# A change to a kernel

A Trainium2 kernel in Tile for eight cores. Each change is traced through the code before it is run; then its result is given, and at the end why.

## The inputs

From the reference program:

~~~python
kernel_name = 'mk_recurrent_d1_jaxref_r8_d59457'
~~~

The reference program's inputs, by name, type and shape, before any split over the cores:

~~~text
L0_attn_x: bfloat16 [4, 1024, 256]
L0_attn_l_q1: bfloat16 [8]
L0_attn_l_k1: bfloat16 [8]
L0_attn_l_q2: bfloat16 [8]
L0_attn_l_k2: bfloat16 [8]
L0_attn_wq: bfloat16 [512, 256]
L0_attn_wk: bfloat16 [512, 256]
L0_attn_wv: bfloat16 [256, 256]
L0_attn_wo: bfloat16 [256, 256]
L0_ffn_router_weight: bfloat16 [8, 256]
L0_ffn_router_bias: bfloat16 [8]
L0_ffn_gate_up_proj: bfloat16 [8, 256, 512]
L0_ffn_gate_up_proj_bias: bfloat16 [8, 512]
L0_ffn_down_proj: bfloat16 [8, 256, 256]
L0_ffn_down_proj_bias: bfloat16 [8, 256]
~~~

## The kernel

This version passes the check below. Lines that stand in the diff are not repeated here, as marked.

~~~python
import math
from contextlib import ExitStack
import ml_dtypes
import numpy as np
import concourse.bass as bass
import concourse.tile as tile
from concourse import mybir
from concourse.kernels.custom_comms.mesh import tile_mesh_allgather_device
BF = mybir.dt.bfloat16
F16 = mybir.dt.float16
F32 = mybir.dt.float32
I32 = mybir.dt.int32
ALU = mybir.AluOpType
AF = mybir.ActivationFunctionType
AX = mybir.AxisListType
L_INIT = 0.8 - 0.6 * math.exp(-0.3)
SCALE = 1.0 / math.sqrt(32.0)
T7 = math.tanh(0.851 * 7.0)
RSQRT_MAGIC = 0x5F3759DF
Y_LO, Y_HI = 1e-29, 1e32
def input_shard_spec():
    return {"L0_attn_x": (("core_a", "core_b"), None, None)}
def _consts():
    ident = np.eye(128, dtype=np.float32)
    tris, nats, natf = [], [], []
    for par in (0, 1):
        kg = np.arange(128)
        qg = 2 * np.arange(64) + par
        vis = kg[:, None] <= qg[None, :]
        tris.append(np.concatenate([vis, vis], 1).astype(np.float32))
        nats.append(np.concatenate([np.where(vis.T, 0.0, -1e30)] * 2, 0).astype(np.float32))
        vf = np.arange(256)[None, :] <= (2 * np.arange(128) + par)[:, None]
        natf.append(np.where(vf, 0.0, -1e30).astype(np.float32))
    return ident, np.stack(tris), np.stack(nats), np.stack(natf)
def _rsqrt(nc, pool, y, v, shape, tag, iters):
    a = pool.tile(shape, F32, name=f"{tag}_a", tag=f"{tag}_a")
    nc.vector.tensor_scalar(y.bitcast(I32), v.bitcast(I32), -0.5, float(RSQRT_MAGIC), ALU.mult, ALU.add)
    for _ in range(iters):
        nc.vector.scalar_tensor_tensor(a[:], y, -0.5, y, ALU.mult, ALU.mult)
        nc.vector.tensor_tensor(a[:], a[:], v, ALU.mult)
        nc.vector.scalar_tensor_tensor(y, a[:], 1.5, y, ALU.add, ALU.mult)
def kernel(tc, ins, outs):
    nc = tc.nc
    V, A, G, PE, SP = nc.vector, nc.scalar, nc.gpsimd, nc.tensor, nc.sync
    ident_np, tri_np, nat_np, natf_np = _consts()
    bf = ml_dtypes.bfloat16
    c_ident = nc.inline_tensor(ident_np.astype(bf), name="c_ident")
    c_tri = nc.inline_tensor(tri_np.astype(bf), name="c_tri")
    c_nat = nc.inline_tensor(nat_np.astype(bf), name="c_nat")
    c_natf = nc.inline_tensor(natf_np.astype(bf), name="c_natf")
    x_in = ins["L0_attn_x"]
    out = outs[0]
    with ExitStack() as es:
        cp = es.enter_context(tc.tile_pool(name="cp", bufs=1))
        wk = es.enter_context(tc.tile_pool(name="wk", bufs=2))
        ps_sc = es.enter_context(tc.tile_pool(name="ps_sc", bufs=2, space=bass.MemoryType.PSUM))
        ps_1 = es.enter_context(tc.tile_pool(name="ps_1", bufs=1, space=bass.MemoryType.PSUM))
        dp = es.enter_context(tc.tile_pool(name="dp", bufs=1, space=bass.MemoryType.DRAM))
        def sc_tile():
            return ps_sc.tile([128, 2, 512], F32, name="sc", tag="sc")
        junk = cp.tile([128, 512], BF, name="junk")
        V.memset(junk[:], 0.0)
        jk = cp.tile([128, 1], F32, name="jk")
        V.memset(jk[:], 1.0)
        eps = cp.tile([128, 1], F32, name="eps")
        V.memset(eps[:], 1e-5)
        A.activation(jk[:], jk[:], AF.Sqrt)
        def warm(n):
# ... lines 69 to 75 stand in the diff
            SP.dma_start(xs[:, 2 * i:2 * i + 2], xv[:, 2 * i:2 * i + 2])
        ident = cp.tile([128, 128], BF, name="ident")
        A.dma_start(ident[:], c_ident[:, :])
        wq_n = cp.tile([128, 4, 256], BF, name="wq_n")
        wk_n = cp.tile([128, 4, 256], BF, name="wk_n")
        wv_n = cp.tile([128, 2, 256], BF, name="wv_n")
        wo_n = cp.tile([128, 2, 256], BF, name="wo_n")
        A.dma_start(wq_n[:], ins["L0_attn_wq"].rearrange("(t p) d -> p t d", p=128))
        A.dma_start(wk_n[:], ins["L0_attn_wk"].rearrange("(t p) d -> p t d", p=128))
        A.dma_start(wv_n[:], ins["L0_attn_wv"].rearrange("(t p) d -> p t d", p=128))
        par = SP.partition_id() & 1
        parv = V.partition_id() & 1
        nat = cp.tile([128, 128], BF, name="nat")
        tri = cp.tile([128, 128], BF, name="tri")
        SP.dma_start(nat[:], c_nat[bass.ds(par, 1)].rearrange("o p c -> (o p) c"))
        SP.dma_start(tri[:], c_tri[bass.ds(par, 1)].rearrange("o p c -> (o p) c"))
        rw_n = cp.tile([8, 256], BF, name="rw_n")
        SP.dma_start(rw_n[:], ins["L0_ffn_router_weight"][:, :])
        rb = cp.tile([8, 1], BF, name="rb")
        SP.dma_start(rb[:], ins["L0_ffn_router_bias"][:].unsqueeze(1))
        gu_in, dn_in = ins["L0_ffn_gate_up_proj"], ins["L0_ffn_down_proj"]
        gw = cp.tile([128, 8, 2, 512], BF, name="gw", tag="big")
        gb = cp.tile([128, 8, 512], BF, name="gb")
        dw = cp.tile([128, 8, 2, 256], BF, name="dw")
        gwm = cp.tile([128, 8, 2, 512], F16, name="gwm")
        gub = cp.tile([8, 512], BF, name="gub")
        gu16 = cp.tile([8, 512], F16, name="gu16")
        SP.dma_start(gub[:], ins["L0_ffn_gate_up_proj_bias"][:, :])
        gud = dp.tile([8, 512], F16, name="gud")
        G.tensor_copy(gu16[:, 0:512:2], gub[:, 0:512:2])
        G.tensor_scalar(gu16[:, 1:512:2], gub[:, 1:512:2], 1.0, None, ALU.add)
        SP.dma_start(gud[:], gu16[:])
        for e0 in (0, 2, 4, 6):
            es_ = slice(e0, e0 + 2)
            SP.dma_start(gb[:, es_], gu_in[e0:e0 + 2, 127, :].unsqueeze(0).to_broadcast([128, 2, 512]))
            SP.dma_start(gw[:, es_], gu_in[e0:e0 + 2].rearrange("e (h p) c -> p e h c", p=128))
            if e0 == 0:
                SP.dma_start(gwm[127:128, :, 0, :], gud[:].unsqueeze(0))
            SP.dma_start(dw[:, es_], dn_in[e0:e0 + 2].rearrange("e (h p) c -> p e h c", p=128))
            if e0 == 0:
                dnb = cp.tile([8, 256], BF, name="dnb")
                SP.dma_start(dnb[:], ins["L0_ffn_down_proj_bias"][:, :])
                lv = cp.tile([128, 4, 8], BF, name="lv")
                for i, n in enumerate(["L0_attn_l_q1", "L0_attn_l_k1", "L0_attn_l_q2", "L0_attn_l_k2"]):
                    SP.dma_start(lv[:, i], ins[n][:].partition_broadcast(128))
            if e0 == 2:
                SP.dma_start(wo_n[:], ins["L0_attn_wo"].rearrange("(t p) d -> p t d", p=128))
        xo = cp.tile([128, 4, 256], BF, name="xo")
        SP.dma_start(xo[:], x_in[0].rearrange("(m p two) d -> two p m d", m=4, two=2)[bass.ds(par, 1)].rearrange("o p m d -> (o p) m d"))
        natf = cp.tile([128, 256], BF, name="natf")
        SP.dma_start(natf[:], c_natf[bass.ds(par, 1)].rearrange("o p c -> (o p) c"))
        id16 = cp.tile([128, 128], F16, name="id16")
        G.tensor_copy(id16[:], ident[:])
        P0 = cp.tile([128, 16, 256], BF, name="P0")
        vv = cp.tile([128, 8, 8, 33], F16, name="vv")
        G.memset(vv[:, :, :, 32:33], 1.0)
        onesc = cp.tile([128, 128], F32, name="onesc")
        G.memset(onesc[:], -1.6 * SCALE / (128.0 * 8.0))
# ... lines 134 to 151 stand in the diff
        ve = cp.tile([128, 8], F32, name="ve")
        xn = cp.tile([128, 8, 256], F16, name="xn")
        xnT = cp.tile([128, 2, 8, 128], F16, name="xnT")
        xoT = cp.tile([128, 2, 512], F16, name="xoT")
        xoM = cp.tile([128, 2, 512], F16, name="xoM")
# ... lines 157 to 230 stand in the diff
            pb = psb[:].bitcast(BF).rearrange("p a b -> p (a b)").rearrange("p (g c q) -> p g c q", g=16, c=2)
            for r in range(4):
                for u in range(2):
                    PE.transpose(pb[:, 2 * r + u].rearrange("p c q -> p (c q)"), pn[:, r, u, :], ident[:])
            for c in range(2):
                V.tensor_copy(P0[:, :, 128:192].rearrange("p (u c r) q -> p c r u q", u=2, c=2)[:, c], pb[:, 0:8, c, :].rearrange("p (r u) q -> p r u q", u=2))
        def moe_weights(e, eng):
            for h, n in ((0, 127), (1, 128)):
                eng.tensor_tensor(gwm[0:n, e, h], gw[0:n, e, h], gb[0:n, e], ALU.subtract)
        gate = cp.tile([128, 4, 256], F16, name="gate")
        W = cp.tile([128, 8, 512], F16, name="W")
        wT = cp.tile([8, 512], F16, name="wT")
        dnb2 = cp.tile([8, 256], BF, name="dnb2")
        rwT = cp.tile([128, 2, 8], F16, name="rwT")
        wd = dp.tile([8, 512], F16, name="wd")
        def router_weights():
            rwm = cp.tile([8, 256], F16, name="rwm")
            rwf = cp.tile([8, 1], F32, name="rwf")
            G.tensor_copy(rwf[:], rw_n[:, 127:128])
            G.tensor_scalar(rwm[:], rw_n[:], rwf[:], None, ALU.subtract)
            G.tensor_copy(rwm[:, 127:128], rb[:])
            psr = ps_1.tile([128, 512], F32, name="psU", tag="psU")
            prv = psr[:].bitcast(F16)
            for h in range(2):
# ... lines 255 to 292 stand in the diff
            for dst, off in ((G_, 0), (U_, 1)):
                for m in range(2):
                    cols = bass.ds(256 * m + off, 128, 2)
                    for h in range(2):
                        PE.matmul(dst[:, m, :], gwm[:, e, h, cols], xoM[:, h, 256 * c:256 * c + 256], start=h == 0, stop=h == 1)
            th = wk.tile([128, 2, 256], F16, name="th")
            A.activation(th[:], G_[:], AF.Tanh, scale=0.851)
            V.tensor_scalar(th[:], th[:], T7, 1.0, ALU.min, ALU.add)
            gl = wk.tile([128, 2, 256], F16, name="gl")
            V.scalar_tensor_tensor(gl[:], G_[:], 7.0, th[:], ALU.min, ALU.mult)
            uc = wk.tile([128, 2, 256], F16, name="uc")
            V.tensor_scalar(uc[:], U_[:], 8.0, -6.0, ALU.min, ALU.max)
            uw = wk.tile([128, 2, 256], F16, name="uw")
# ... lines 306 to 314 stand in the diff
            th = wk.tile([128, 2, 256], F32, name="sth")
# ... lines 316 to 328 stand in the diff
            Pr[m] = [cp.tile([128, 2, 256 * (m + 1)], BF, name=f"P{m}_{i}") for i in range(NR)]
            for tl in Pr[m]:
                G.memset(tl[:, :, 0:64], 0.0)
        cnt = {1: 0, 2: 0, 3: 0}
        def pair_scores(m, pr):
            t, r0 = pr // 2, 2 * (pr % 2)
            if m == 0:
                P = P0[:, 2 * pr:2 * pr + 2, :]
            else:
                P = Pr[m][cnt[m] % NR]
                cnt[m] += 1
                P = P[:]
            order = [2 * m + 1, 2 * m] + list(range(2 * m))
            nb = (len(order) + 3) // 4
            for b in range(nb):
                blk = order[4 * b:4 * b + 4]
                ps = sc_tile()
                for i, j in enumerate(blk):
                    for r2 in range(2):
                        r = r0 + r2
                        lo = 64 if (j == 2 * m + 1 or m == 0) else 0
                        PE.matmul(ps[:, r2, 128 * i + lo:128 * i + 128], kT[32 * r:32 * r + 32, t, 128 * j:128 * j + 128],
                                  qT[32 * r:32 * r + 32, t, 128 * m + lo:128 * m + 128], start=True, stop=True, tile_position=(32 * r, 0))
                if m == 0:
                    A.activation(P.rearrange("p r (b x) -> p r b x", b=2)[:, :, :, 64:128], ps[:, :, 0:256].rearrange("p r (b x) -> p r b x", b=2)[:, :, :, 64:128], AF.Exp, bias=cb[:], scale=SCALE)
                    V.tensor_tensor(P[:, :, 64:128], P[:, :, 64:128], tri[:, 0:64].unsqueeze(1).to_broadcast([128, 2, 64]), ALU.mult)
                else:
                    lo = 64 if b == 0 else 0
                    n = 128 * len(blk)
                    A.activation(P[:, :, 512 * b + lo:512 * b + n], ps[:, :, lo:n], AF.Exp, bias=cb[:], scale=SCALE)
                    if b == 0:
                        V.tensor_tensor(P[:, :, 64:192], P[:, :, 64:192], tri[:].unsqueeze(1).to_broadcast([128, 2, 128]), ALU.mult)
            return P, order
        def pair_av(av, P, order, pr):
            for r2 in range(2):
                hv = (2 * pr + r2) % 8
                for i, j in enumerate(order):
                    PE.matmul(av[:, hv, :], P[:, r2, 128 * i:128 * i + 128], vv[:, j, hv, :], start=i == 0, stop=i == len(order) - 1)
# ... lines 367 to 373 stand in the diff
            le = cp.tile([128, 2], F32, name="le")
            V.tensor_tensor(lp[:], lv[:, 0:4:2], lv[:, 1:4:2], ALU.mult)
# ... lines 376 to 382 stand in the diff
            V.reciprocal(rs[:], Y[:, m, half])
            if half == 0:
                om = wk.tile([128, 8, 32], F32, name="om")
                V.tensor_tensor(om[:], av[:, :, 0:32], rs[:].unsqueeze(2).to_broadcast([128, 8, 32]), ALU.mult)
            else:
                V.tensor_scalar(rs[:], rs[:], nlam[:], None, ALU.mult)
                o2 = wk.tile([128, 8, 32], F32, name="o2")
                V.tensor_tensor(o2[:], av[:, :, 0:32], rs[:].unsqueeze(2).to_broadcast([128, 8, 32]), ALU.mult)
                V.tensor_tensor(om[:], om[:], o2[:], ALU.add)
            return om
        def attn_out(m, om):
            sq = wk.tile([128, 64, 4], F32, name="sq")
            omf = om[:].rearrange("p h d -> p (h d)")
            G.tensor_tensor(sq[:].rearrange("p g k -> p (g k)"), omf, omf, ALU.mult)
            ms = wk.tile([128, 64], F32, name="ms")
            V.tensor_reduce(ms[:], sq[:], AX.X, ALU.add)
            V.tensor_scalar(ms[:], ms[:], 0.25, 1e-6, ALU.mult, ALU.add)
            rr = wk.tile([128, 64], F32, name="rr")
            _rsqrt(nc, wk, rr[:], ms[:], [128, 64], "rms", 2)
            on = wk.tile([128, 64, 4], F16, name="on")
            V.tensor_tensor(on[:], omf.rearrange("p (g k) -> p g k", k=4), rr[:].unsqueeze(2).to_broadcast([128, 64, 4]), ALU.mult)
            pst = ps_1.tile([128, 8, 33], F32, name="psA", tag="psA")
            ptv = pst[:].rearrange("p a b -> p (a b)").bitcast(F16)
            onf = on[:].rearrange("p g k -> p (g k)")
            for h in range(2):
                PE.transpose(ptv[:, 128 * h:128 * h + 128], onf[:, 128 * h:128 * h + 128], id16[:])
            oT = wk.tile([128, 2, 128], F16, name="oT")
            V.tensor_copy(oT[:].rearrange("p a b -> p (a b)"), ptv[:, 0:256])
# ... lines 411 to 429 stand in the diff
            for half in range(2):
                av = ps_1.tile([128, 8, 33], F32, name="psA", tag="psA")
                for hv in range(8):
                    g = 8 * half + hv
                    t, r = g // 4, g % 4
                    ps = sc_tile()
                    pf = ps[:].rearrange("p a b -> p (a b)")
                    for j in range(nb):
                        PE.matmul(pf[:, 128 * j:128 * j + 128], qT[32 * r:32 * r + 32, t, 128 * m:128 * m + 128],
                                  kT[32 * r:32 * r + 32, t, 128 * j:128 * j + 128], start=True, stop=True, tile_position=(32 * r, 0))
                    fs = sm[:].rearrange("p a b c -> p (a b c)")
                    if m:
                        V.tensor_copy(fs[:, 0:256 * m], pf[:, 0:256 * m])
                    V.tensor_tensor(fs[:, 256 * m:256 * m + 256], pf[:, 256 * m:256 * m + 256], natf[:], ALU.add)
                    fm = wk.tile([128, 1], F32, name="fm")
                    V.tensor_reduce(fm[:], fs[:, 0:128 * nb], AX.X, ALU.max)
                    V.tensor_scalar(fs[:, 0:128 * nb], fs[:, 0:128 * nb], fm[:], None, ALU.subtract)
                    fp = pn[:].rearrange("p a b c -> p (a b c)")
                    A.activation(fp[:, 0:128 * nb], fs[:, 0:128 * nb], AF.Exp, scale=SCALE)
                    pst = sc_tile()
                    ptb = pst[:].bitcast(BF).rearrange("p a b -> p (a b)")
                    for j in range(nb):
                        PE.transpose(ptb[:, 128 * j:128 * j + 128], fp[:, 128 * j:128 * j + 128], ident[:])
                    ft = Pr[3][0][:, 0, :]
                    V.tensor_copy(ft[:, 0:128 * nb], ptb[:, 0:128 * nb])
                    for j in range(nb):
                        PE.matmul(av[:, hv, :], ft[:, 128 * j:128 * j + 128], vv[:, j, hv, :], start=j == 0, stop=j == nb - 1)
                om = half_out(m, half, av, om)
            attn_out(m, om)
        send = cp.tile([128, 4, 256], BF, name="send")
        every = cp.tile([128, 4, 8, 256], BF, name="every", tag="big")
        ov = out.rearrange("b (m p two) d -> m p b two d", m=4, two=2)
        def finish(ms):
            ms_ = slice(ms[0], ms[-1] + 1)
            for m in ms:
                tmp = wk.tile([128, 256], F16, name="tmp")
                V.tensor_tensor(tmp[:], satt[:, m], gate[:, m], ALU.mult)
                V.tensor_tensor(send[:, m, :], tmp[:], xo[:, m, :], ALU.add)
            with tc.collective(replica_groups=[list(range(8))], shared_outs=[every[:, m] for m in ms], sems=len(ms)) as cc:
                for i, m in enumerate(ms):
                    cc.remote_dma_broadcast_einops(every[:, m], send[:, m], remote_sem=cc.sems[i], repeat="R p f -> S p R f")
                for i, m in enumerate(ms):
                    cc.wait_inc(cc.sems[i], 16, acquire=[every[:, m]])
            for m in ms:
                SP.dma_start(ov[m], every[:, m].rearrange("p (b two) d -> p b two d", two=2))
        def guard(ms):
            n = len(ms)
            ok = wk.tile([128, 16 * n], F32, name="ok")
            okn = wk.tile([128, 1], F32, name="okn")
            flag = wk.tile([1, 1], I32, name="flag")
            Yf = Y[:, ms[0]:ms[-1] + 1].rearrange("p m u h -> p (m u h)")
            V.tensor_scalar(ok[:], Yf, Y_LO, None, ALU.is_ge)
            V.scalar_tensor_tensor(ok[:], Yf, Y_HI, ok[:], ALU.is_le, ALU.mult)
            V.tensor_reduce(okn[:], ok[:], AX.X, ALU.add)
            psf = ps_1.tile([128, 8, 33], F32, name="psA", tag="psA")
            PE.matmul(psf[0:1, 0, 0:1], okn[:], ones[:, 0:1], start=True, stop=True)
            V.tensor_copy(flag[:], psf[0:1, 0, 0:1])
            cnt_ok = nc.values_load(flag[0:1, 0:1], min_val=0, max_val=2048 * n)
            with tc.If(cnt_ok < 2048 * n, preferred_fallthrough_block=False):
                for m in ms:
                    attn_tile_exact(m)
        moe = moe_gen()
        state = {"w": 0.0, "r": 0}
        def advance(w, per, off, top):
            state["w"] += w
# ... lines 495 to 528 stand in the diff
        finish((2, 3))
~~~

## The check

Each version is built for the chip and then run in the instruction-level simulator with its race detector on. The run must end, and the outputs must be finite and agree with the reference within bounds. A version can fail by a data race, a semaphore race, a deadlock, NaN or inf, wrong values, a read of memory that it has not written, or a refusal by the build. The simulator fills memory that was never written with NaN and refuses most reads of bytes that still belong to an earlier tile. Tile gives a tile its slot at its first write; tiles of one tag take their slots in the order in which the code first writes them, while other ready work may be reordered; a deadlock over slots is found when the kernel is built.

## Change 1, to the kernel above

~~~diff
--- before.py
+++ after.py
@@ -69,7 +69,6 @@
             ps = ps_1.tile([128, 512], F32, name="psA", tag="psA")
             for _ in range(n):
                 PE.matmul(ps[:], junk[:, 0:128], junk[:], start=True, stop=True)
-        warm(8)
         xv = x_in[0].rearrange("(j p) d -> p j d", p=128)
         xs = cp.tile([128, 8, 256], BF, name="xs")
         for i in range(4):
@@ -134,18 +133,16 @@
         ones = cp.tile([128, 128], F32, name="ones")
         G.memset(ones[:], 1.0)
         G.memset(P0[:, :, 0:64], 0.0)
-        def transpose_weight(src, nt, name, scale=None):
-            dst = cp.tile([128, 2, nt * 128], F16 if scale else BF, name=name)
-            for h in range(2):
-                ps = sc_tile()
-                pv = ps[:].bitcast(BF).rearrange("p a b -> p (a b)")
-                for t in range(nt):
-                    PE.transpose(pv[:, t * 128:(t + 1) * 128], src[:, t, h * 128:(h + 1) * 128], ident[:])
-                A.activation(dst[:, h, :], pv[:, 0:nt * 128], AF.Copy, scale=scale or 1.0)
-            return dst
-        wqT = transpose_weight(wq_n, 4, "wqT")
-        wkT = transpose_weight(wk_n, 4, "wkT")
-        wvT = transpose_weight(wv_n, 2, "wvT")
+        def weight_to_psum(src, nt, h):
+            ps = sc_tile()
+            pv = ps[:].bitcast(BF).rearrange("p a b -> p (a b)")
+            for t in range(nt):
+                PE.transpose(pv[:, t * 128:(t + 1) * 128], src[:, t, h * 128:(h + 1) * 128], ident[:])
+            return pv
+        wqT = cp.tile([128, 2, 512], BF, name="wqT")
+        wkT = cp.tile([128, 2, 512], BF, name="wkT")
+        wvT = cp.tile([128, 2, 256], BF, name="wvT")
+        woT = cp.tile([128, 2, 256], F16, name="woT")
         st = cp.tile([128, 8, 6], F32, name="st")
         mv = cp.tile([128, 8, 2], F32, name="mv")
         rstd = cp.tile([128, 8], F32, name="rstd")
@@ -157,74 +154,126 @@
         G.memset(xoM[96:128, 0, :], 1.0)
         kT = cp.tile([128, 4, 1024], F16, name="kT")
         qT = cp.tile([128, 4, 512], F16, name="qT")
-        def ln_half(half):
-            js = range(4 * half, 4 * half + 4)
-            sl = slice(4 * half, 4 * half + 4)
-            hs = slice(512 * half, 512 * half + 512)
-            os_ = slice(256 * half, 256 * half + 256)
+        def stats(*js):
             for j in js:
                 V.bn_stats(st[:, j], xs[:, j])
+        def aggr(*js):
             for j in js:
                 V.bn_aggr(mv[:, j], st[:, j])
+        def std(half):
+            sl = slice(4 * half, 4 * half + 4)
             A.activation(ve[:, sl], mv[:, sl, 1], AF.Sqrt, bias=eps[:])
-            V.reciprocal(rstd[:, sl], ve[:, sl])
+        def normalize(*js):
             for j in js:
                 V.tensor_scalar(xn[:, j], xs[:, j], mv[:, j, 0:1], rstd[:, j:j + 1], ALU.subtract, ALU.mult)
-            ps = sc_tile()
+        def xn_to_psum(half, ps):
             pv = ps[:].bitcast(F16).rearrange("p a b -> p (a b)").rearrange("p (h c) -> p h c", h=2)
-            for h in range(2):
-                for jj, j in enumerate(js):
-                    PE.transpose(pv[:, h, jj * 128:(jj + 1) * 128], xn[:, j, h * 128:(h + 1) * 128], id16[:])
-                V.tensor_copy(xoT[:, h, os_], pv[:, h, bass.ds(parv, 256, 2)])
-                A.copy(xnT[:, h, sl, :], pv[:, h, 0:512].rearrange("p (j c) -> p j c", j=4))
-        def proj_half(half):
-            hs = slice(512 * half, 512 * half + 512)
-            os_ = slice(256 * half, 256 * half + 256)
-            psq = [ps_1.tile([128, 2, 256], F32, name=n, tag=n) for n in ("psG", "psU")]
-            for t in (0, 2, 1, 3):
+            for jj in range(4):
                 for h in range(2):
-                    PE.matmul(psq[t % 2][:, t // 2, :], wqT[:, h, t * 128:(t + 1) * 128], xoT[:, h, os_], start=h == 0, stop=h == 1)
+                    PE.transpose(pv[:, h, jj * 128:(jj + 1) * 128], xn[:, 4 * half + jj, h * 128:(h + 1) * 128], id16[:])
+            return pv
+        def one_bank(n):
+            return ps_1.tile([128, 2, 256], F32, name=n, tag=n)
+        mx = cp.tile([128, 4, 2], F32, name="mx")
+        mxs = cp.tile([128, 1], F32, name="mxs")
+        sm = cp.tile([128, 4, 2, 128], F32, name="sm")
+        pn = cp.tile([128, 4, 2, 128], BF, name="pn")
+        cb = cp.tile([128, 1], F32, name="cb")
+        ET = mybir.EngineType
+        with tc.manual_schedule(engines={ET.PE, ET.Activation, ET.DVE}):
+            warm(8)
+            stats(0, 1, 2, 3)
+            aggr(0, 1, 2, 3)
+            std(0)
+            pwq = [weight_to_psum(wq_n, 4, h) for h in range(2)]
+            for h in range(2):
+                A.copy(wqT[:, h, :], pwq[h][:, 0:512])
+            stats(4)
+            V.reciprocal(rstd[:, 0:4], ve[:, 0:4])
+            normalize(0, 1, 2, 3)
+            warm(2)
+            pwk = [weight_to_psum(wk_n, 4, h) for h in range(2)]
+            for h in range(2):
+                A.copy(wkT[:, h, :], pwk[h][:, 0:512])
+            stats(5, 6)
+            pv = xn_to_psum(0, one_bank("psY"))
+            pwv = [weight_to_psum(wv_n, 2, h) for h in range(2)]
+            for h in range(2):
+                V.tensor_copy(xoT[:, h, 0:256], pv[:, h, bass.ds(parv, 256, 2)])
+                A.copy(xnT[:, h, 0:4, :], pv[:, h, 0:512].rearrange("p (j c) -> p j c", j=4))
+            stats(7)
+            aggr(4, 5, 6, 7)
+            std(1)
+            for h in range(2):
+                A.copy(wvT[:, h, :], pwv[h][:, 0:256])
+            A.activation(jk[:], jk[:], AF.Exp)
+            psq = [one_bank(n) for n in ("psG", "psU")]
+            for i in range(2):
+                for t in (i, i + 2):
+                    for h in range(2):
+                        PE.matmul(psq[i][:, t // 2, :], wqT[:, h, t * 128:(t + 1) * 128], xoT[:, h, 0:256], start=h == 0, stop=h == 1)
+            V.reciprocal(rstd[:, 4:8], ve[:, 4:8])
+            normalize(4, 5)
+            psk = []
             for i in range(2):
                 ps = sc_tile()
+                psk.append(ps)
                 for t2 in range(2):
                     t = i + 2 * t2
                     for h in range(2):
-                        PE.matmul(ps[:, t2, :], wkT[:, h, t * 128:(t + 1) * 128], xnT[:, h, 4 * half:4 * half + 4, :], start=h == 0, stop=h == 1)
-                V.tensor_copy(qT[:, i::2, os_], psq[i][:])
-                A.copy(kT[:, i::2, hs], ps[:])
-        def proj_v(half):
-            ps = sc_tile()
+                        PE.matmul(ps[:, t2, :], wkT[:, h, t * 128:(t + 1) * 128], xnT[:, h, 0:4, :], start=h == 0, stop=h == 1)
+                V.tensor_copy(qT[:, i::2, 0:256], psq[i][:])
+            A.copy(kT[:, 0::2, 0:512], psk[0][:])
+            V.tensor_copy(kT[:, 1::2, 0:128], psk[1][:, :, 0:128])
+            A.copy(kT[:, 1::2, 128:512], psk[1][:, :, 128:512])
+            pse = []
+            for r in range(4):
+                n = ("psA", "psY", "psG", "psU")[r]
+                ps = one_bank(n)
+                pse.append(ps)
+                PE.matmul(ps[:, 0], ident[:], nat[:].unsqueeze(1).to_broadcast([128, 2, 128]), start=True, stop=False)
+            for u in range(2):
+                for c in range(2):
+                    t = 2 * u + c
+                    for r in range(4):
+                        PE.matmul(pse[r][64 * c:64 * c + 64, 0, 128 * u:128 * u + 128], qT[32 * r:32 * r + 32, t, 0:64], kT[32 * r:32 * r + 32, t, 0:128], start=False, stop=u == 1, tile_position=(32 * r, 64 * c))
+            psv = sc_tile()
             for jj in range(4):
                 for h in range(2):
-                    PE.matmul(ps[:, jj // 2, 256 * (jj % 2):256 * (jj % 2) + 256], xnT[:, h, 4 * half + jj, :], wvT[:, h, :], start=h == 0, stop=h == 1)
-            A.copy(vv[:, 4 * half:4 * half + 4, :, 0:32], ps[:].rearrange("p b (u h d) -> p (b u) h d", u=2, h=8))
-        warm(12)
-        ln_half(0)
-        proj_half(0)
-        mx = cp.tile([128, 4, 2], F32, name="mx")
-        sm = cp.tile([128, 4, 2, 128], F32, name="sm")
-        pn = cp.tile([128, 4, 2, 128], BF, name="pn")
-        cb = cp.tile([128, 1], F32, name="cb")
-        pse = []
-        for r in range(4):
-            n = ("psG", "psU", "psA", "psY")[r]
-            ps = ps_1.tile([128, 2, 128], F32, name=n, tag=n)
-            pse.append(ps)
-            PE.matmul(ps[:], ident[:], nat[:].unsqueeze(1).to_broadcast([128, 2, 128]), start=True, stop=False)
-        for u in range(2):
-            for c in range(2):
-                t = 2 * u + c
-                for r in range(4):
-                    PE.matmul(pse[r][64 * c:64 * c + 64, u, :], qT[32 * r:32 * r + 32, t, 0:64], kT[32 * r:32 * r + 32, t, 0:128], start=False, stop=u == 1, tile_position=(32 * r, 64 * c))
-        for r in range(4):
-            V.tensor_reduce(mx[:, r], pse[r][:], AX.X, ALU.max)
-        mxs = cp.tile([128, 1], F32, name="mxs")
-        V.tensor_reduce(mxs[:], mx[:], AX.XY, ALU.add)
-        for r in range(4):
-            V.tensor_tensor(sm[:, r], pse[r][:], mx[:, r].unsqueeze(2).to_broadcast([128, 2, 128]), ALU.subtract)
-        psc = ps_1.tile([128, 512], F32, name="psG", tag="psG")
-        PE.matmul(psc[:, 0:1], onesc[:], mxs[:], start=True, stop=True)
-        V.tensor_copy(cb[:], psc[:, 0:1])
+                    PE.matmul(psv[:, jj // 2, 256 * (jj % 2):256 * (jj % 2) + 256], xnT[:, h, jj, :], wvT[:, h, :], start=h == 0, stop=h == 1)
+            A.copy(vv[:, 0:4, :, 0:32], psv[:].rearrange("p b (u h d) -> p (b u) h d", u=2, h=8))
+            for r in range(4):
+                V.tensor_reduce(mx[:, r], pse[r][:, 0].rearrange("p (u k) -> p u k", u=2), AX.X, ALU.max)
+            V.tensor_reduce(mxs[:], mx[:], AX.XY, ALU.add)
+            V.tensor_tensor(sm[:, 0], pse[0][:, 0].rearrange("p (u k) -> p u k", u=2), mx[:, 0].unsqueeze(2).to_broadcast([128, 2, 128]), ALU.subtract)
+        def cb_and_rest():
+            PE.matmul(pse[0][:, 1, 0:1], onesc[:], mxs[:], start=True, stop=True)
+            V.tensor_copy(cb[:], pse[0][:, 1, 0:1])
+            for r in range(1, 4):
+                V.tensor_tensor(sm[:, r], pse[r][:, 0].rearrange("p (u k) -> p u k", u=2), mx[:, r].unsqueeze(2).to_broadcast([128, 2, 128]), ALU.subtract)
+        def half1_x():
+            normalize(6, 7)
+            pv = xn_to_psum(1, one_bank("psY"))
+            for h in range(2):
+                V.tensor_copy(xoT[:, h, 256:512], pv[:, h, bass.ds(parv, 256, 2)])
+                A.copy(xnT[:, h, 4:8, :], pv[:, h, 0:512].rearrange("p (j c) -> p j c", j=4))
+        def half1_k(t):
+            ps = ps_1.tile([128, 512], F32, name="psG", tag=("psG", "psU")[t % 2])
+            for h in range(2):
+                PE.matmul(ps[:], wkT[:, h, t * 128:(t + 1) * 128], xnT[:, h, 4:8, :], start=h == 0, stop=h == 1)
+            A.copy(kT[:, t, 512:1024], ps[:])
+        def half1_q(i):
+            ps = one_bank("psY")
+            for t in (i, i + 2):
+                for h in range(2):
+                    PE.matmul(ps[:, t // 2, :], wqT[:, h, t * 128:(t + 1) * 128], xoT[:, h, 256:512], start=h == 0, stop=h == 1)
+            V.tensor_copy(qT[:, i::2, 256:512], ps[:])
+        def half1_v(i):
+            ps = one_bank("psY")
+            for jj in range(2):
+                for h in range(2):
+                    PE.matmul(ps[:, jj, :], xnT[:, h, 4 + 2 * i + jj, :], wvT[:, h, :], start=h == 0, stop=h == 1)
+            A.copy(vv[:, 4 + 2 * i:6 + 2 * i, :, 0:32], ps[:].rearrange("p u (h d) -> p u h d", h=8))
         def first_rows():
             A.activation(pn[:], sm[:], AF.Exp, scale=SCALE)
             psb = sc_tile()
@@ -255,38 +304,40 @@
                 PE.transpose(prv[:, 8 * h:8 * h + 8], rwm[:, h * 128:(h + 1) * 128], id16[0:8, 0:8])
             V.tensor_copy(rwT[:], prv[:, 0:16].rearrange("p (h e) -> p h e", h=2))
             V.tensor_scalar(dnb2[:], dnb[:], 2.0, None, ALU.mult)
-        def router(half):
-            os_ = slice(256 * half, 256 * half + 256)
-            G.tensor_copy(xoM[0:127, 0, os_], xoT[0:127, 0, os_])
-            G.tensor_copy(xoM[:, 1, os_], xoT[:, 1, os_])
+        def router():
+            for half in range(2):
+                os_ = slice(256 * half, 256 * half + 256)
+                G.tensor_copy(xoM[0:127, 0, os_], xoT[0:127, 0, os_])
+                G.tensor_copy(xoM[:, 1, os_], xoT[:, 1, os_])
             psr = ps_1.tile([128, 512], F32, name="psU", tag="psU")
-            for m in range(2):
+            for m in range(4):
                 for h in range(2):
-                    PE.matmul(psr[:, 8 * m:8 * m + 8], xoM[:, h, 256 * half + 128 * m:256 * half + 128 * m + 128], rwT[:, h, :], start=h == 0, stop=h == 1)
-            lg = wk.tile([128, 2, 8], F32, name="lg")
-            V.tensor_copy(lg[:], psr[:, 0:16].rearrange("p (m e) -> p m e", m=2))
-            t8 = wk.tile([128, 2, 8], F32, name="t8")
-            for m in range(2):
+                    PE.matmul(psr[:, 8 * m:8 * m + 8], xoM[:, h, 128 * m:128 * m + 128], rwT[:, h, :], start=h == 0, stop=h == 1)
+            lg = cp.tile([128, 4, 8], F32, name="lg")
+            V.tensor_copy(lg[:], psr[:, 0:32].rearrange("p (m e) -> p m e", m=4))
+            t8 = cp.tile([128, 4, 8], F32, name="t8")
+            for m in range(4):
                 V.max(t8[:, m], lg[:, m])
-            wgt = wk.tile([128, 2, 8], F32, name="wgt")
-            msk = wk.tile([128, 2, 8], F32, name="msk")
-            V.tensor_tensor(wgt[:], lg[:], t8[:, :, 0:1].to_broadcast([128, 2, 8]), ALU.subtract)
-            V.tensor_tensor(msk[:], lg[:], t8[:, :, 1:2].to_broadcast([128, 2, 8]), ALU.is_ge)
+            wgt = cp.tile([128, 4, 8], F32, name="wgt")
+            msk = cp.tile([128, 4, 8], F32, name="msk")
+            V.tensor_tensor(wgt[:], lg[:], t8[:, :, 0:1].to_broadcast([128, 4, 8]), ALU.subtract)
+            V.tensor_tensor(msk[:], lg[:], t8[:, :, 1:2].to_broadcast([128, 4, 8]), ALU.is_ge)
             A.activation(wgt[:], wgt[:], AF.Exp)
             V.tensor_tensor(wgt[:], wgt[:], msk[:], ALU.mult)
-            wsum = wk.tile([128, 2], F32, name="wsum")
+            wsum = cp.tile([128, 4], F32, name="wsum")
             V.tensor_reduce(wsum[:], wgt[:], AX.X, ALU.add)
             V.tensor_scalar(wsum[:], wsum[:], 2.0, None, ALU.mult)
             V.reciprocal(wsum[:], wsum[:])
-            wg16 = wk.tile([128, 2, 8], F16, name="wg16")
-            V.tensor_tensor(wg16[:], wgt[:], wsum[:].unsqueeze(2).to_broadcast([128, 2, 8]), ALU.mult)
+            wg16 = cp.tile([128, 4, 8], F16, name="wg16")
+            V.tensor_tensor(wg16[:], wgt[:], wsum[:].unsqueeze(2).to_broadcast([128, 4, 8]), ALU.mult)
             psr = ps_1.tile([128, 512], F32, name="psU", tag="psU")
             prv = psr[:].bitcast(F16)
-            for m in range(2):
+            for m in range(4):
                 PE.transpose(prv[0:8, m * 128:(m + 1) * 128], wg16[:, m], id16[:])
-            V.tensor_copy(wT[:, os_], prv[0:8, 0:256])
-            SP.dma_start(wd[:, os_], wT[:, os_])
-            SP.dma_start(W[:, :, os_], wd[:, os_].unsqueeze(0).to_broadcast([128, 8, 256]))
+            V.tensor_copy(wT[:], prv[0:8, 0:512])
+            SP.dma_start(wd[:], wT[:])
+            SP.dma_start(W[:, :, 0:256], wd[:, 0:256].unsqueeze(0).to_broadcast([128, 8, 256]))
+            SP.dma_start(W[:, :, 256:512], wd[:, 256:512].unsqueeze(0).to_broadcast([128, 8, 256]))
         def moe_round(c, e, psy):
             G_ = ps_1.tile([128, 2, 256], F32, name="psG", tag="psG")
             U_ = ps_1.tile([128, 2, 256], F32, name="psU", tag="psU")
@@ -306,9 +357,10 @@
             G.tensor_tensor(uw[:], uc[:], W[:, e, 256 * c:256 * c + 256].unsqueeze(1).to_broadcast([128, 2, 256]), ALU.mult)
             ac = wk.tile([128, 2, 256], F16, name="ac")
             V.tensor_tensor(ac[:], uw[:], gl[:], ALU.mult)
+            yield
             for tt in range(2):
                 for m in range(2):
-                    PE.matmul(psy[:, tt, :], ac[:, m, 128 * tt:128 * tt + 128], dw[:, e, m, :], start=(e == 0 and m == 0 and tt == 0), stop=False)
+                    PE.matmul(psy[c][:, tt, :], ac[:, m, 128 * tt:128 * tt + 128], dw[:, e, m, :], start=(e == 0 and m == 0 and tt == 0), stop=False)
         def moe_end(c, psy):
             for tt in range(2):
                 PE.matmul(psy[:, tt, :], wT[:, 256 * c + 128 * tt:256 * c + 128 * tt + 128], dnb2[:], start=False, stop=tt == 1)
@@ -316,13 +368,28 @@
             A.activation(th[:], psy[:], AF.Tanh, scale=0.5)
             V.scalar_tensor_tensor(gate[:, 2 * c:2 * c + 2], th[:], 1.0, psy[:], ALU.add, ALU.mult)
         def moe_gen():
+            back = None
+            psy = {}
             for c in (0, 1):
-                psy = ps_1.tile([128, 2, 256], F32, name="psY", tag="psY")
                 for e in range(8):
-                    moe_round(c, e, psy)
-                    if e == 7:
-                        moe_end(c, psy)
+                    if e == 0:
+                        psy[c] = None
+                    fr = moe_round(c, e, psy)
+                    next(fr)
+                    if back:
+                        moe_back(back, psy)
+                    back = (c, e, fr)
+                    if (c, e) == (1, 7):
+                        moe_back(back, psy)
                     yield
+        def moe_back(back, psy):
+            c, e, fr = back
+            if e == 0:
+                psy[c] = ps_1.tile([128, 2, 256], F32, name="psY", tag="psY")
+            for _ in fr:
+                pass
+            if e == 7:
+                moe_end(c, psy[c])
         NR = 4
         Pr = {}
         for m in (1, 2, 3):
@@ -367,7 +434,6 @@
         satt = cp.tile([128, 4, 256], F16, name="satt")
         Y = cp.tile([128, 4, 2, 8], F32, name="Y")
         nlam = cp.tile([128, 1], F32, name="nlam")
-        late = {}
         def lam():
             lp = cp.tile([128, 2, 8], F32, name="lp")
             ls = cp.tile([128, 2], F32, name="ls")
@@ -376,7 +442,12 @@
             V.tensor_reduce(ls[:], lp[:], AX.X, ALU.add)
             A.activation(le[:], ls[:], AF.Exp)
             V.tensor_scalar(nlam[:], le[:, 1:2], le[:, 0:1], -L_INIT, ALU.subtract, ALU.add)
-            late["woT"] = transpose_weight(wo_n, 2, "woT", scale=0.5 * (1.0 - L_INIT))
+            for h in range(2):
+                ps = one_bank("psY")
+                pv = ps[:].bitcast(BF).rearrange("p a b -> p (a b)")
+                for t in range(2):
+                    PE.transpose(pv[:, t * 128:(t + 1) * 128], wo_n[:, t, h * 128:(h + 1) * 128], ident[:])
+                A.activation(woT[:, h, :], pv[:, 0:256], AF.Copy, scale=0.5 * (1.0 - L_INIT))
         def half_out(m, half, av, om):
             V.tensor_copy(Y[:, m, half], av[:, :, 32])
             rs = wk.tile([128, 8], F32, name="rs")
@@ -411,19 +482,28 @@
             pss = ps_1.tile([128, 8, 33], F32, name="psA", tag="psA")
             psv = pss[:].rearrange("p a b -> p (a b)")[:, 0:256]
             for h in range(2):
-                PE.matmul(psv, oT[:, h, :], late["woT"][:, h, :], start=h == 0, stop=h == 1)
+                PE.matmul(psv, oT[:, h, :], woT[:, h, :], start=h == 0, stop=h == 1)
             V.tensor_copy(satt[:, m, :], psv)
-        def attn_tile(m):
-            om = None
-            for half in range(2):
-                av = ps_1.tile([128, 8, 33], F32, name="psA", tag="psA")
-                for pp in range(4):
-                    pr = 4 * half + pp
+        def attn_gen():
+            back = []
+            av = om = None
+            units = [(m, pr) for m in (1, 0, 2, 3) for pr in range(8)]
+            for n in range(len(units) + 1):
+                if n < len(units):
+                    m, pr = units[n]
                     P, order = pair_scores(m, pr)
+                    back.append((m, pr, P, order))
+                if n:
+                    m, pr, P, order = back.pop(0)
+                    if pr % 4 == 0:
+                        av = ps_1.tile([128, 8, 33], F32, name="psA", tag="psA")
                     pair_av(av, P, order, pr)
-                    yield
-                om = half_out(m, half, av, om)
-            attn_out(m, om)
+                    if pr % 4 == 3:
+                        om = half_out(m, pr // 4, av, om)
+                    if pr == 7:
+                        attn_out(m, om)
+                if n < len(units):
+                    yield units[n]
         def attn_tile_exact(m):
             om = None
             nb = 2 * m + 2
@@ -495,34 +575,26 @@
             while state["r"] < top and state["w"] >= state["r"] * per + off:
                 next(moe)
                 state["r"] += 1
-        proj_v(0)
-        router_weights()
-        router(0)
-        first_rows()
+        sched = {
+            (1, 0): [cb_and_rest],
+            (1, 1): [half1_x],
+            (1, 2): [router_weights, router],
+            (1, 3): [lambda: [half1_k(t) for t in range(4)]],
+            (1, 4): [lambda: [half1_q(i) for i in range(2)]],
+            (1, 5): [lambda: [half1_v(i) for i in range(2)], first_rows],
+            (1, 6): [lam],
+            (2, 3): [lambda: guard((0, 1))],
+            (2, 4): [lambda: finish((0, 1))],
+        }
         for e in range(8):
             moe_weights(e, G)
-        ln_half(1)
-        for m in (1, 0):
-            for i, _ in enumerate(attn_tile(m)):
-                if m == 1 and i == 1:
-                    proj_half(1)
-                if m == 1 and i == 2:
-                    proj_v(1)
-                if m == 1 and i == 3:
-                    lam()
-                if m == 1 and i == 5:
-                    router(1)
-                advance(2 * m + 3, 7.5, 10, 8)
-        while state["r"] < 8:
-            next(moe)
-            state["r"] += 1
-        guard((0, 1))
-        state["w"] = 0
-        for m in (2, 3):
-            for i, _ in enumerate(attn_tile(m)):
-                advance(2 * m + 3, 14.0, 14.0 * -8 + 8, 14)
-                if m == 2 and i == 0:
-                    finish((0, 1))
+        for m, pr in attn_gen():
+            for f in sched.get((m, pr), ()):
+                f()
+            if m == 1 and pr >= 4 or m == 0:
+                advance(1.0, 1.4, 0, 8)
+            elif m >= 2:
+                advance(1.0, 2.0, -4, 14)
         guard((2, 3))
         for _ in moe:
             pass
~~~

### Trace

1. The hunks in order.
- `warm(8)` leaves its early place; it returns later, with `warm(2)` beside it (tag psA).
- `transpose_weight` becomes `weight_to_psum` (tag sc). `wqT`, `wkT`, `wvT` and `woT` become plain `cp` tiles.
- `ln_half`, `proj_half`, `proj_v` and the straight-line maximum and `cb` code become small helpers plus a `tc.manual_schedule` block for PE, ACT and DVE. Tags psA, psY, psG, psU and sc are touched, and so are `mx`, `mxs`, `sm`, `pn` and `cb`. The write of `cb` moves into `cb_and_rest`. The second half becomes `half1_x`, `half1_k`, `half1_q` and `half1_v`.
- `router` handles four m blocks at once; its small tiles move to `cp`.
- `moe_round` becomes a generator with a front and a back; `moe_gen` and `moe_back` lag one round. `psy` is looked up at the back (tag psY).
- `lam` transposes `wo_n` through psY into `woT`; `attn_out` reads `woT`.
- `attn_tile` becomes `attn_gen`: scores one unit ahead of `pair_av`, units in m order 1, 0, 2, 3.
- The driver uses the table `sched`, then `advance`.

2. PSUM space. `ps_sc` holds 2 slots of [128, 2, 512] F32, 4 KiB per partition each, so 4 banks. `ps_1` has the four tags psA, psY, psG, psU at one bank each. `one_bank` is 2 × 256 × 4 = 2048 bytes, and the `half1_k` tile is 512 × 4 = 2048. The total is 8 banks, no growth.

3. Do the weight transposes outlive their sc slots? First writes run pwq0, pwq1, pwk0, pwk1, pwv0, pwv1, psk0, psk1, psv. `A.copy(wqT...)` for both halves comes before `pwk`, `A.copy(wkT...)` before `pwv`, and `A.copy(wvT...)` before `psk`. At `psv` the copies of `psk[0]` are already issued. Every reuse has its last reader earlier in the code, so two slots are enough.

4. Does accumulation in `pse` survive? Each `pse[r]` is one full bank. The ident matmul with `start=True` writes `ps[:, 0]`, 256 columns on 128 partitions, so all four quadrants have their bits set on those columns. The following matmuls use `start=False` on 64c..64c+63 and columns 128u..128u+127, and add the scores to the mask. For u=0,1 and c=0,1, t = 2u+c is 0, 1, 2, 3. The later `PE.matmul(pse[0][:, 1, 0:1], ..., start=True)` clears the bank's bits, but the Trainium skill's PSUM page states that bits, not data, are cleared, and no accumulation is left open. `sm[:, 0]` was read out already. Row tiles write separate tiles, hence separate banks. This closes.

5. Are the half-0 operands in place for the first scores? Unit (1, 0) has m=1, t=0, r0=0, and `order` = [3, 2, 0, 1]. It reads `kT` columns 0..511 and `qT` columns 128..255. `psk[0]` fills `kT[:, 0::2, 0:512]`; t=1 and t=3 come from `V.tensor_copy(kT[:, 1::2, 0:128])` plus the ACT copy of 128..511. `qT[:, i::2, 0:256]` covers all t. These are written.

6. What else does unit (1, 0) read? `pair_scores` is unchanged, and for m=1, b=0 it issues `A.activation(P[:, :, 512 * b + lo:512 * b + n], ps[:, :, lo:n], AF.Exp, bias=cb[:], scale=SCALE)` with lo=64, n=512. So `cb` must hold a value before this instruction. Who writes it? In the new code `cb = cp.tile([128, 1], F32, name="cb")` allocates only. The one write is `V.tensor_copy(cb[:], pse[0][:, 1, 0:1])` inside `cb_and_rest`. The manual block ends with `sm[:, 0]` and never calls it.

7. When is `cb_and_rest` called? The driver is `for m, pr in attn_gen(): for f in sched.get((m, pr), ()): f()`. On the first `next`, `attn_gen` has n=0 and `units[0]` = (1, 0). It runs `P, order = pair_scores(m, pr)`, appends to `back`, skips `if n:`, and only then reaches `yield units[n]`. The loop body gets (1, 0) after that and calls `cb_and_rest`. The sequence traced is therefore: scores matmuls, Exp with `bias=cb[:]`, tri multiply, then the matmul into `pse[0]` and the write of `cb`.

8. Could a reordering rescue it? Dependencies are taken in the order of the code: the Exp is a read of `cb` with no earlier write, and the later copy can at most be a write after that read. Nothing makes the Exp wait for the copy. Before the change the copy to `cb` stood ahead of all attention code. Unit (1, 1) and later ones do read a written `cb`; only the first unit is exposed, with 128 partitions and 2 × 448 columns. Nothing else in the printed lines (no memset, no earlier fill) writes `cb`. This follows through to a read of bytes that nobody has written.

9. Remaining places. Does `router` at (1, 2) find both halves of `xoT`? `half1_x` at (1, 1) writes 256..511; yes. `half1_k` and `half1_v` run by (1, 5), before unit (2, 0) needs keys 512..767. `first_rows` at (1, 5) fills P0 columns 128..191, and `pair_av` for m=0 comes after (1, 7).

10. Does psY lock up? At (1, 4) w=1, and one front runs. At (1, 5) w=2 ≥ 1.4, so the second front runs and `moe_back` opens `psy[0]` on psY. At (1, 6) `lam` wants psY twice, while `psy[0]` ends only with the back of (0, 7), issued at (2, 0) when w=13 ≥ 8·2−4=12. `attn_out(1)` needs `woT`, so psA stalls until then. The expert rounds use psG, psU, `W`, `gwm` and `wk` tags that do not need `woT` or psA, so later ready work can finish `psy[0]`. No cycle is visible in the data, though it rests on that work being passed ahead.

11. Weighing. The read of `cb` in the first unit is certain on every schedule and sits ahead of all later doubts; the psY stall is only possible. The forecast is a failure on the Exp for unit (1, 0), which reads `cb` before any write. NaN in `P` would be a consequence of the same read. Because the tile gets its slot only at its first write, the build may be where it is noticed, but its nature is an unwritten read.

Verdict before the run: it reads memory that it has not written, or goes out of bounds (chance of passing: 4 in 100).

### Result

The version deadlocked.

~~~text
concourse.bass_interp.DeadlockException: Deadlock detected!
Tile psA_1230 (needed by I-1231, InstMatmult from kernel.py::565) is waiting for a slot of tag 'psA' (without tag= or offset=, a tile's tag is its name) of pool 'ps_1' (bufs=1); all of that tag's slots are held by psA_1127.
If the tiles on a line above must be live at the same time, raise bufs= for their tag or give some of them another tag.
Core 0, ins I-1232, InstTensorCopy from kernel.py::566 deadlocked waiting for instruction I-1231, InstMatmult from kernel.py::565 to complete in instruction I-1232
Core 0, ins I-1234, InstTensorLoad from kernel.py::567 deadlocked waiting for instruction I-1232, InstTensorCopy from kernel.py::566 to complete in instruction I-1234
Core 0, ins I-1235, InstTensorLoad from kernel.py::567 deadlocked waiting for instruction I-1232, InstTensorCopy from kernel.py::566 to complete in instruction I-1235
Core 0, ins I-1241, InstRegisterAlu from kernel.py::567 deadlocked waiting for instruction I-1238, InstTensorLoad from kernel.py::567 to start in instruction I-1241
Core 0, ins I-1243, InstRegisterAlu from kernel.py::567 deadlocked waiting for instruction I-1238, InstTensorLoad from kernel.py::567 to start in instruction I-1243
Core 0, ins I-1245, InstRegisterAlu from kernel.py::567
~~~

## Trying a fix

Line 565 fits `psf` in `guard`: `psA_1230`, wanted by matmul I-1231, waits for `psA_1127`; I-1232 is the copy to `flag`, and 567 its load. The message is cut at I-1245. `sched` calls `guard((0, 1))` at (2, 3). By then `attn_gen` has run `pair_av` for (2, 0) to (2, 2) into `av`, likely `psA_1127`. Its last uses, `pair_av` for (2, 3) and `half_out`, follow the `If`, which cannot start without `flag`. The lagged `attn_gen` with that table entry set it off. The guard needs psA closed: (2, 4) supplies it. `finish` follows at (2, 5). The same slip of one unit is in steps 6 to 8: `cb_and_rest` must precede the first Exp.

~~~diff
--- before.py
+++ after.py
@@ -576,6 +576,6 @@
                 next(moe)
                 state["r"] += 1
+        cb_and_rest()
         sched = {
-            (1, 0): [cb_and_rest],
             (1, 1): [half1_x],
             (1, 2): [router_weights, router],
@@ -584,6 +584,6 @@
             (1, 5): [lambda: [half1_v(i) for i in range(2)], first_rows],
             (1, 6): [lam],
-            (2, 3): [lambda: guard((0, 1))],
-            (2, 4): [lambda: finish((0, 1))],
+            (2, 4): [lambda: guard((0, 1))],
+            (2, 5): [lambda: finish((0, 1))],
         }
         for e in range(8):
~~~

At (2, 4) `half_out` has already read `av`, so `psf` and the arm's psA tiles find the slot free. One `om` of m=2 stays open, leaving one of two slots for the arm's `om` tiles, which follow one another. `psy[1]` and one `ac` also cross the `If`, but the arm asks for neither tag. `cb` is now written before its first read. A race or numerical fault hidden behind the build failure remains possible; passing is more likely. Chance of passing: 77 in 100.

The patched version deadlocked.

~~~text
concourse.bass_interp.DeadlockException: Deadlock detected!
Tile om_1423 (needed by I-1306, BassTileConditionalBlock from kernel.py::568) is waiting for a slot of tag 'om' (without tag= or offset=, a tile's tag is its name) of pool 'wk' (bufs=2); only 1 of that tag's slots is held (by om_1281), but this control-flow block can't start until as many are free as its body uses.
If the tiles on a line above must be live at the same time, raise bufs= for their tag or give some of them another tag.
Core 0, ins I-1946, InstMatmult from kernel.py::417 deadlocked waiting for instruction I-1904, InstMatmult from kernel.py::532 to start in instruction I-1946
Core 0, ins I-1947, InstMatmult from kernel.py::417 deadlocked waiting for instruction I-1904, InstMatmult from kernel.py::532 to start in instruction I-1947
[cut]
~~~

### A second try, on top of the first

The first fault is gone: no tile waits for psA now. The patch fell short on tag `om`, for its forecast counted one free slot as enough. The message says that the conditional block I-1306 (line 568) needs as many slots free as its body uses; its `om_1423` waits while `om_1281` holds one of two. At (2, 4) `half_out` has just written the `om` of m=2 half 0, read again only after pair (2, 7), behind the block. The arm calls `half_out` for m=0 and m=1, hence two `om` tiles. The matmuls I-1946 and I-1947 only wait behind; the rest is cut. The repair can keep the open `om` out of the arm's tag. The tag is split by `m // 2`.

~~~diff
--- before.py
+++ after.py
@@ -454,5 +454,5 @@
             V.reciprocal(rs[:], Y[:, m, half])
             if half == 0:
-                om = wk.tile([128, 8, 32], F32, name="om")
+                om = wk.tile([128, 8, 32], F32, name="om", tag=f"om{m // 2}")
                 V.tensor_tensor(om[:], av[:, :, 0:32], rs[:].unsqueeze(2).to_broadcast([128, 8, 32]), ALU.mult)
             else:
~~~

The arm of `guard((0, 1))` now uses only tag om0, whose tiles ended with `attn_out(0)`; the open tile of m=2 sits in om1. The last guard runs after every `om` is finished, so its use of om1 finds both slots free. Two more slots of 1 KiB per partition should fit in SBUF. `ac` and `psy[1]` stay open, in tags that the arm does not use. The simulator has yet to see this version, so a race could still appear. Chance of passing: 80 in 100.

The patched version passed the check.

The run confirms both moves and the split of `om`; the patched version was not run on a chip. It cures both deadlocks and the unwritten read, though no run tested the `cb_and_rest()` edit alone. Given up are the first unit's scores ahead of the `cb` code, one unit of delay for guard and `finish`, and 2 KiB per partition for the extra tag. Giving the arm's `om` its own tag should also serve.

## Why change 1 failed

Two rules decide the case, both shown by the runs. A slot is free only after the last use of its tile, and an instruction written after a `tc.If` cannot pass it if it first writes a tile of a tag that the block's body also first writes. So a tile that is open across the block must not hold a slot on which the block, or the flag that it reads, depends.

The second message adds that a control-flow block starts only when as many slots of a tag are free as its body uses. The arm's `om` tiles follow one another, yet both slots are reserved at the start. One open `om` of m=2 is therefore enough to stop it.

The older kernel called the first guard after the `attn_tile` loops for m=1 and m=0 had ended and before m=2 began. Neither an `av` nor an `om` was open there.

A third rule concerns `cb`: a generator runs its code up to the `yield` before the loop body sees the unit, so a callback for (1, 0) comes after that unit's Exp. The older kernel wrote `cb` ahead of all attention code.

On a chip. The build stops while the instructions are being ordered, so no program exists and nothing reaches a chip.

The trace in hindsight. No step visited `(2, 3): [lambda: guard((0, 1))]`. Step 9 checked the entries up to (1, 5) and step 10 only `lam` and psY. Following `attn_gen` to the yield of (2, 3) would have shown `av` open while `guard` asks for psA. Step 2 counted banks, which says nothing about how long a slot is held. Step 10's finding of no cycle for psY holds: no If lies between `lam` and the closing of `psy[0]` at (2, 0).

Steps 6 and 7 are right about the code: unit (1, 0) reads `cb` before `cb_and_rest` writes it. No run reached that fault, since the build stopped first. The patched version removes it by dropping the (1, 0) entry and calling `cb_and_rest()` before the loop. Step 11 erred in ranking that read ahead of everything: a deadlock over slots is found at the build.

To carry over. When a software-pipelined generator is driven by a table of callbacks, list at each yield which tiles are still open, and check that no callback containing an If needs their slots before their last use. Count for the If all the slots that its body uses, even where its tiles follow one another.
